# A change to a kernel

A Trainium2 kernel in raw Bass. Each change is traced through the code before it is run; then its result is given, and at the end why.

## The inputs

From the reference program:

~~~python
kernel_name = 'mk_flamingo_gated_d2_seqx_r4_41f237'
~~~

The reference program's inputs, by name, type and shape:

~~~text
x: float32 [2, 1024, 256]
ctx_1024: float32 [2, 77, 256]
fside_BxSxS2_0: float32 [2, 1024, 77]
g_xattn: float32 [2]
g_ffn: float32 [2]
L0_xattn_w_q: float32 [256, 256]
L0_xattn_w_k: float32 [256, 256]
L0_xattn_w_v: float32 [256, 256]
L0_xattn_w_o: float32 [256, 256]
L0_ffn_w1: float32 [1024, 256]
L0_ffn_w2: float32 [256, 1024]
L1_xattn_Wq: float32 [256, 256]
L1_xattn_bq: float32 [256]
L1_xattn_Wk: float32 [256, 256]
L1_xattn_bk: float32 [256]
L1_xattn_Wv: float32 [256, 256]
L1_xattn_bv: float32 [256]
L1_xattn_Wo: float32 [256, 256]
L1_xattn_bo: float32 [256]
L1_xattn_distance_scaling: float32 []
L1_ffn_router_w: float32 [8, 256]
L1_ffn_router_b: float32 [8]
L1_ffn_w1: float32 [8, 256, 1024]
L1_ffn_b1: float32 [8, 1024]
L1_ffn_w2: float32 [8, 1024, 256]
L1_ffn_b2: float32 [8, 256]
L1_ffn_gamma: float32 [256]
L1_ffn_beta: float32 [256]
~~~

## The kernel

This version passes the check below. Parts that the changes do not touch are left out, as marked.

~~~python
import numpy as np
from contextlib import ExitStack
import concourse.bass as bass
from concourse import mybir
F32, F16 = mybir.dt.float32, mybir.dt.float16
ALU = mybir.AluOpType
ACT = mybir.ActivationFunctionType
AX = mybir.AxisListType
B, S, D, H, KEYS, HID = 2, 1024, 256, 16, 77, 1024
HD = D // H
N = B * S
NT = N // 128
UR = 256
NU = N // UR
UPB = NU // B
DK = D // 128
FK = HID // 128
HH = H // 2
TPH = 5
KR = -(-HH * KEYS // TPH)
KC = KR * TPH
VW = HD + 1
VH0 = [t * KR // KEYS for t in range(TPH)]
VHN = [min(HH, ((t + 1) * KR - 1) // KEYS + 1) - VH0[t] for t in range(TPH)]
SLOTS = max(VHN)
SX = 16.0
SW = 16.0
SY = SX * SW
SK = 16.0
SSC = SY * SK / HD ** -0.5
SM = 1024.0
SV = 64.0
SONE = SV / SX
SHIFT = 8.0
MAGIC = 1.5 * 2.0 ** 23
EPS = 1e-5
def build(nc, io):
    es = ExitStack()
    with es:
        def sb(name, shape, dt=F32):
            return es.enter_context(nc.sbuf_tensor(name, shape, dt))
        def sem(name):
            return es.enter_context(nc.semaphore(name))
        id32 = sb("id32", [128, 128])
        id16 = sb("id16", [128, 128], F16)
# ... lines 46 to 54 left out
        wraw = {}
# ... lines 56 to 60 left out
        whl = {}
# ... lines 62 to 79 left out
        NSC = 5
# ... lines 81 to 99 left out
        xT = [sb(f"xT_{p}", [128, DK, N], F16) for p in ("hi", "lo")]
# ... lines 101 to 103 left out
        mT = sb("mT", [2 * H, 2, UR], F16)
# ... lines 105 to 110 left out
        xn = sb("xn", [128, 2, 2, D]); xnk = tw_raw[:, :, :].rearrange("p a (t d) -> p (a t) d", d=D)
        xq = sb("xq", [128, 2, 2, D], F16)
# ... lines 113 to 121 left out
        ps = [es.enter_context(nc.psum_tensor(f"ps{i}", [128, 512], F32)) for i in range(2)]
        psD2 = es.enter_context(nc.psum_tensor("psD", [128, 2, 512], F32))
        psBE = es.enter_context(nc.psum_tensor("psBE", [128, 2, 512], F32))
        psT = [es.enter_context(nc.psum_tensor(f"psT{i}", [128, 512], F32)) for i in range(2)]
        psQ, psG = ps
        psD = [psD2[:, i, :] for i in range(2)]
        def hps(n):
            return (psD2, psBE)[n % 2][:, :, :].rearrange("p b c -> p (b c)")
        def hTps(j):
            return (psT[0], psQ)[j][:, :].bitcast(F16)[:, 0:FK * 128].rearrange("p (c r) -> p c r", c=FK)
        def eps_(n):
            return (psD2[:, 0, :], psD2[:, 1, :], psBE[:, 0, :], psBE[:, 1, :])[n % 4]
# ... lines 134 to 151 left out
            def __init__(self, tag, names):
                self.s = {n: sem(f"{n}_{tag}") for n in names.split()}
            def __getitem__(self, n):
                return self.s[n]
        A = [Stage(f"a{l}", "pq pm pmT psc ppv poT pwo pxT qhi qlo mx ms mTc exp phi plo norm oTh oTl res app xn q1 xTh xTl")
             for l in (0, 1)]
        F = Stage("f0", "pm1 phT pm2 pxT gelu amax q1 hq hTc res xn xTh xTl")
        E = Stage("f1", "pm1 pm2 relu hhi hlo y var xgb out")
        L0 = Stage("l0", "xn pxT xTh xTl")
        C_ONES, C_ID, C_HMASK, C_SEL, C_VM, C_MIND, C_ID16, C_IDM, C_ALL = range(1, 10)
        def ge(eng, s, n):
            if n > 0:
                eng.wait_ge(s, n)
        def parts(tile, u):
            return [t[:, :, u * UR:(u + 1) * UR] for t in tile]
# ... lines 167 to 196 left out
        def _(pool):
            def link(i):
                n_pool[0] += 1
                i.then_inc(c_pool, 1)
                pool.wait_ge(c_pool, n_pool[0])
            def diag(t, v):
                link(nc.gpsimd.memset(t[:, :], 0.0))
                nc.gpsimd.affine_select(out=t[:, :], in_=t[:, :], compare_op=ALU.not_equal, fill=v, base=0,
                                        pattern=[[-1, 128]], channel_multiplier=1).then_inc(s_const, 1)
            def keys_low(l):
                pool.wait_ge(s_ks, l + 1)
                for c in range(DK):
                    for b in range(B):
                        i = nc.gpsimd.tensor_tensor(
                            kt[l][1][:, c, b, 0:HH * KEYS].rearrange("p (h k) -> p h k", h=HH),
                            ksp[1][:, c:c + 1, b * KEYS:(b + 1) * KEYS].to_broadcast([128, HH, KEYS]),
                            hmask[:, :].unsqueeze(2).to_broadcast([128, HH, KEYS]), ALU.mult)
                i.then_inc(s_ktl, 1)
            def rsqrt(n):
                pool.wait_ge(s_var, n + 1)
                nc.gpsimd.tensor_tensor(lns[:, n % 4, 1, :], lns[:, n % 4, 0, :], mhalf[:, :], ALU.pow).then_inc(s_rs, 1)
            nc.gpsimd.memset(epsc[:, 1:2], 1e-9)
            nc.gpsimd.memset(epsc[:, 3:4], MAGIC)
            def normalise(n, out, u, scale):
                rsqrt(n)
                g = lns[:, n % 4, :, :]
                pool.wait_ge(s_rs, n + 1)
                link(nc.gpsimd.tensor_tensor(g[:, 2, :], g[:, 1, :], g[:, 1, :], ALU.mult))
                link(nc.gpsimd.tensor_tensor(g[:, 3, :], g[:, 0, :], g[:, 2, :], ALU.mult))
                link(nc.gpsimd.tensor_scalar(g[:, 4, :], g[:, 3, :], -0.5 * scale, 1.5 * scale, ALU.mult, ALU.add))
                link(nc.gpsimd.tensor_tensor(g[:, 5, :], g[:, 4, :], g[:, 1, :], ALU.mult))
                link(nc.gpsimd.tensor_tensor(out, xs[:, 2 * u:2 * u + 2, :],
                                             mv[:, n % 4, :, 0:1].to_broadcast([128, 2, D]), ALU.subtract))
                return nc.gpsimd.tensor_tensor(out, out, g[:, 5, :].unsqueeze(2).to_broadcast([128, 2, D]), ALU.mult)
# ... lines 231 to 276 left out
            def plo_unit(l, u):
                a = A[l]
                for r in range(5):
                    n = 5 * u + r
                    pool.wait_ge(a["phi"], n + 1)
                    ge(pool, a["ppv"], 2 * (u - 1))
                    nc.gpsimd.tensor_tensor(pl[:, u % 2, 2 * r:2 * r + 2, :], p32[:, n % 4, :, :],
                                            ph[:, u % 2, 2 * r:2 * r + 2, :], ALU.subtract).then_inc(a["plo"], 1)
# ... lines 285 to 297 left out
            for u in range(NU):
                if u == 0:
                    pool.wait_ge(A[0]["xn"], 2 * NU)
                if u == 2:
                    pool.wait_ge(A[0]["psc"], 5 * NU)
                    keys_low(1)
                ge(pool, F["pxT"], u - 1)
                normalise(2 * NU + u, xn[:, u % 2, :, :], u, SX).then_inc(F["xn"], 1)
            pool.wait_ge(s_gsc, 3)
            pool.wait_ge(s_tw, 8)
            for s in range(NU + 3):
# ... lines 309 to 311 left out
                if 0 <= u < NU:
                    normalise(3 * NU + u, xnk[:, 2 * u:2 * u + 2, :], u, SX).then_inc(A[1]["xn"], 1)
            for u in range(NU):
                pool.wait_ge(A[1]["res"], u + 1)
# ... lines 316 to 321 left out
        def _(act):
# ... lines 323 to 334 left out
            def tables_kv(l):
# ... lines 336 to 345 left out
                ge(act, s_v, l)
                a_(v32[:, :, :], psD[1][0:KEYS, :].rearrange("p (b d) -> p b d", b=B), ACT.Copy, scale=SV).then_inc(s_v32, 1)
            def xT_hi(stage, u, bank=psT[1]):
                act.wait_ge(stage["pxT"], u + 1)
                a_(xT[0][:, :, u * UR:(u + 1) * UR], bank[:, :].rearrange("p (c r) -> p c r", c=DK),
                   ACT.Copy).then_inc(stage["xTh"], 1)
            act.wait_ge(s_const, C_ONES)
            a_(epsc[:, 0:1], epsc[:, 1:2], ACT.Copy)
            tables_kv(0)
            for u in (0, 1):
                w = "qo"[u]
                act.wait_ge(d_w[0, w], 16)
                a_(whl[0, w][0][:, :, :], wraw[0, w][:, :, :], ACT.Copy, scale=SW).then_inc(s_sph, 1)
                xT_hi(L0, u, psT[u])
            act.wait_ge(s_bc, 2)
            a_(gate[:, :], bc[:, 0:4], ACT.Tanh).then_inc(s_gate, 1)
            def setup(s, r):
                if s < 3 and r == (2 if s == 0 else 4):
                    xT_hi(L0, 2 * s + 2, psT[0])
                if s == 0 and r in (0, 2):
                    k = r // 2
                    raw, w, d = ((tw1_raw, tw1, d_tw1), (tw2_raw, tw2, d_tw2))[k]
                    act.wait_ge(d, 16)
                    a_(w[:, :, :], raw[:, :, :], ACT.Abs, accum_out=wsum[:, k:k + 1]).then_inc(s_abs, 1)
                if s in (3, 4) and r in (1, 2, 4, 5):
                    i = {1: 0, 2: 1, 4: 2, 5: 3}[r]
                    if s == 3 and i == 0:
                        act.wait_ge(s_ws, 1)
                        act.wait_ge(s_const, C_ALL)
                    k = s - 3
                    raw = tw_raw[:, k, i * 512:(i + 1) * 512]
                    a_(raw, raw, ACT.Identity, scale=wrs[:, k:k + 1], bias=epsc[:, 3:4]).then_inc(s_tr, 1)
                t = slice(r // 3 * NT // 2, (r // 3 + 1) * NT // 2)
                c = slice(r // 3 * N // 2, (r // 3 + 1) * N // 2)
                if s == 5 and r in (1, 4):
                    act.wait_ge(s_ln, 2)
                    act.wait_ge(s_gsc, 3)
                    a_(bN[:, t, :], distN[:, t, :], ACT.Copy, scale=dcol[:, 0:1])
                if s == 6 and r in (1, 4):
                    a_(bT[0][:, c], distT[:, c], ACT.Copy, scale=dcol[0:KEYS, 0:1]).then_inc(s_bt, 1)
                if s in (4, 5) and r == 3:
                    w = "qo"[s - 4]
                    act.wait_ge(d_w[1, w], 16)
                    a_(whl[1, w][0][:, :, :], wraw[1, w][:, :, :], ACT.Copy, scale=SW).then_inc(s_sph, 1)
            def expert_weights(s, r):
                raw, w, d = ((ew1_raw, ew1, d_ew1), (ew2_raw, ew2, d_ew2))[s - 2]
                if r == 1:
                    act.wait_ge(d, 16)
                n = w[0].shape[1] // 2
                i = r // 3
                a_(w[0][:, i * n:(i + 1) * n, :], raw[:, i * n:(i + 1) * n, :], ACT.Copy, scale=SW).then_inc(s_sph, 1)
            def attn_slot(l, s):
                a = A[l]
                u = s
                if u < NU:
                    act.wait_ge(a["pq"], u + 1)
                    ge(act, a["psc"], 5 * (u - 1))
                    for c in range(DK):
                        if l == 0:
                            i = a_(q[0][:, u % 2, c, :], psQ[:, c * UR:(c + 1) * UR], ACT.Copy)
                        else:
                            i = a_(q[0][:, u % 2, c, :], psQ[:, c * UR:(c + 1) * UR], ACT.Identity, bias=bqs[:, c:c + 1])
                    i.then_inc(a["qhi"], 1)
                u = s - 1
                if 0 <= u < NU:
                    act.wait_ge(a["pmT"], u + 1)
                    ge(act, a["psc"], 5 * (u - 1))
                    a_(mT[:, u % 2, :], psT[1][0:2 * H, 0:UR // 2].bitcast(F16), ACT.Copy).then_inc(a["mTc"], 1)
                u = s - 5
                if 0 <= u < NU:
                    if l == 0:
                        act.wait_ge(a["pxT"], u + 1)
                        a_(xT[0][:, :, u * UR:(u + 1) * UR],
                           psT[0][:, 0:256].bitcast(F16).rearrange("p (c r) -> p c r", c=DK),
                           ACT.Copy).then_inc(a["xTh"], 1)
                    else:
                        xT_hi(a, u, psT[0])
                for r in range(6):
                    if l == 0:
                        setup(s, r)
                    if l == 1 and s in (2, 3) and r in (1, 4):
                        expert_weights(s, r)
                    u = s - 1
                    n = 5 * u + r
                    if r < 5 and 0 <= u < NU:
                        act.wait_ge(a["psc"], n + 1)
                        ge(act, a["plo"], n - 3)
                        a_(p32[:, n % 4, :, :], psD[n % 2][0:KR, :].rearrange("p (t r) -> p t r", t=2),
                           ACT.Exp, scale=1.0 / SSC).then_inc(a["exp"], 1)
                    if r > 0 and 0 <= u < NU:
                        n -= 1
                        act.wait_ge(a["exp"], n + 1)
                        ge(act, a["ppv"], 2 * (u - 1))
                        a_(ph[:, u % 2, 2 * r - 2:2 * r, :], p32[:, n % 4, :, :], ACT.Copy).then_inc(a["phi"], 1)
                    u = s - 3
                    if r == 2 and 0 <= u < NU:
                        act.wait_ge(a["poT"], u + 1)
                        ge(act, a["pwo"], u - 1)
                        a_(oT[0][:, u % 2, :, :], psT[0][:, :].rearrange("p (c r) -> p c r", c=DK),
                           ACT.Copy).then_inc(a["oTh"], 1)
                    u = s - 4
                    if r == 5 and l == 0 and 0 <= u < NU:
                        act.wait_ge(a["xn"], 2 * u + 1)
                        for j in (0, 1):
                            i = a_(xn[:, u % 2, j, :], xn[:, u % 2, j, :], ACT.Identity, scale=am[:, 2, j:j + 1],
                                   bias=epsc[:, 3:4])
                        i.then_inc(a["q1"], 1)
            def ternary_first(s):
                f = F
                u = s
                if u < NU:
                    for j in (0, 1):
                        n = 2 * u + j
                        act.wait_ge(f["pm1"], n + 1)
                        if u > 0:
                            act.wait_ge(f["amax"], u)
                            act.wait_ge(f["q1"], 2 * u)
                        a_(h32[:, j, :], hps(n), ACT.Gelu, scale=dq1[:, n:n + 1]).then_inc(f["gelu"], 1)
                u = s - 1
                if 0 <= u < NU:
                    for j in (0, 1):
                        act.wait_ge(f["phT"], 2 * u + j + 1)
                        ge(act, f["pm2"], u - 1)
                        a_(hqT[:, u % 2, j, :, :], hTps(j), ACT.Copy).then_inc(f["hTc"], 1)
            def ternary_second(s):
                f = F
                u = s
                if u < NU:
                    for j in (0, 1):
                        n = 2 * u + j
                        act.wait_ge(f["amax"], u + 1)
                        ge(act, f["hq"], n - 1)
                        a_(hq1[:, j, :], h32[:, j, :], ACT.Identity, scale=ham[:, 2, j:j + 1], bias=epsc[:, 3:4]).then_inc(f["q1"], 1)
                u = s - 3
                if 0 <= u < NU:
                    xT_hi(f, u)
            def ternary_slot(s):
                ternary_first(s)
                ternary_second(s)
# ... lines 485 to 499 left out
            for s in range(NU + 2):
# ... lines 501 to 503 left out
                if s == 0:
                    act.wait_ge(d_dist, 32)
                    a_(distN[:, :, :], distN[:, :, :], ACT.Ln, bias=epsc[:, 1:2]).then_inc(s_ln, 1)
                    a_(distT[:, :], distT[:, :], ACT.Ln, bias=epsc[0:KEYS, 1:2]).then_inc(s_ln, 1)
                if s == NU:
                    tables_kv(1)
# ... lines 510 to 530 left out
        def _(dve):
            v = nc.vector
            def link(i):
                n_dve[0] += 1
                i.then_inc(c_dve, 1)
                dve.wait_ge(c_dve, n_dve[0])
            def stats(n, src, eps=EPS):
                for j in (0, 1):
                    i = v.bn_stats(st[:, n % 4, j, :], src[:, j, :])
                link(i)
                for j in (0, 1):
                    i = v.bn_aggr(mv[:, n % 4, j, :], st[:, n % 4, j, :])
                link(i)
                v.tensor_scalar(lns[:, n % 4, 0, :], mv[:, n % 4, :, 1], eps, None, ALU.add).then_inc(s_var, 1)
            def refine(n, scale):
                g = lns[:, n % 4, :, :]
                dve.wait_ge(s_rs, n + 1)
                link(v.tensor_tensor(g[:, 2, :], g[:, 1, :], g[:, 1, :], ALU.mult))
                link(v.tensor_tensor(g[:, 3, :], g[:, 0, :], g[:, 2, :], ALU.mult))
                link(v.tensor_scalar(g[:, 4, :], g[:, 3, :], -0.5 * scale, 1.5 * scale, ALU.mult, ALU.add))
                link(v.tensor_tensor(g[:, 5, :], g[:, 4, :], g[:, 1, :], ALU.mult))
                return g[:, 5, :]
            def apply(n, out, src, r):
                for j in (0, 1):
                    i = v.tensor_scalar(out[:, j, :], src[:, j, :], mv[:, n % 4, j, 0:1], r[:, j:j + 1],
                                        ALU.subtract, ALU.mult)
                return i
            def xT_lo(stage, u, bank=psT[1]):
                dve.wait_ge(stage["xTh"], u + 1)
                v.tensor_tensor(xT[1][:, :, u * UR:(u + 1) * UR], bank[:, :].rearrange("p (c r) -> p c r", c=DK),
                                xT[0][:, :, u * UR:(u + 1) * UR], ALU.subtract).then_inc(stage["xTl"], 1)
            def split_keys(l):
                dve.wait_ge(s_k32, l + 1)
                ge(dve, s_ktl, l)
                link(v.tensor_copy(ksp[0][:, :, :], k32[:, :, :]))
                v.tensor_tensor(ksp[1][:, :, :], k32[:, :, :], ksp[0][:, :, :], ALU.subtract).then_inc(s_ks, 1)
            def keys_high(l, i):
                c, b = divmod(i, B)
                if l == 1 and i == 0:
                    dve.wait_ge(A[0]["psc"], 5 * NU)
                v.tensor_tensor(kt[l][0][:, c, b, 0:HH * KEYS].rearrange("p (h k) -> p h k", h=HH),
                                ksp[0][:, c:c + 1, b * KEYS:(b + 1) * KEYS].to_broadcast([128, HH, KEYS]),
                                hmask[:, :].unsqueeze(2).to_broadcast([128, HH, KEYS]), ALU.mult).then_inc(s_kt, 1)
            def tables_v(l, step):
                if step == 0:
                    dve.wait_ge(s_v32, l + 1)
                    ge(dve, s_vop, 4 * l)
                    link(v.tensor_copy(vsp[0][:, :, 0:D], v32[:, :, :]))
                    v.tensor_tensor(vsp[1][:, :, 0:D], v32[:, :, :], vsp[0][:, :, 0:D], ALU.subtract).then_inc(s_v, 1)
                    return
                b, hf = divmod(step - 1, 2)
                dve.wait_ge(s_vop, 4 * l + step)
                for p in (0, 1):
                    src = psG[0:KR, p * 240:(p + 1) * 240].rearrange("p (t s d) -> p t s d", t=TPH, s=SLOTS)
                    i = v.tensor_tensor((vo, vlo)[p][l][:, b, hf, :, :, 0:HD], src,
                                        vm[:, :, :].unsqueeze(3).to_broadcast([KR, TPH, SLOTS, HD]), ALU.mult)
                i.then_inc(s_vo, 1)
                v.tensor_scalar(vo[l][:, b, hf, :, :, HD], vm[:, :, :], SM * SONE, None, ALU.mult).then_inc(s_vo, 1)
            def ln0_stats(u):
                dve.wait_ge(d_x[u], 16)
                stats(u, xs[:, 2 * u:2 * u + 2, :])
            def ln0_apply(u, r):
                ge(dve, L0["pxT"], u - 1)
                apply(u, xn[:, u % 2, :, :], xs[:, 2 * u:2 * u + 2, :], r).then_inc(L0["xn"], 1)
            def split_low(k, raw, hl):
                dve.wait_ge(s_sph, k)
                v.scalar_tensor_tensor(hl[1][:, :, :], raw[:, :, :], SW, hl[0][:, :, :],
                                       ALU.mult, ALU.subtract).then_inc(s_spl, 1)
# ... lines 599 to 614 left out
            def ln0_steps(s, r):
                u = 2 * s + 2 + r // 3
                if r % 3 == 2 and u + 2 < NU:
                    ln0_stats(u + 2)
                if r == (3 if s == 0 else 5):
                    xT_lo(L0, 2 * s + 2, psT[0])
            def small_columns(r):
                if r == 0:
                    dve.wait_ge(s_gate, 1)
                    dve.wait_ge(d_col, 16 * 6)
                    v.tensor_scalar(gsc[:, :], gate[:, :], 1.0 / SY, None, ALU.mult)
                    v.tensor_scalar(bqs[:, :], bq_c[:, :], SY, None, ALU.mult)
                    v.tensor_scalar(bks[:, :], bk_c[:, :], SK, None, ALU.mult)
                    v.tensor_scalar(b1s[:, :], b1_c[:, :], SX, None, ALU.mult)
                    link(v.tensor_scalar(dcol[:, :], bc[:, 4:5], -1.0, None, ALU.mult))
                    link(v.tensor_tensor(dcol[:, :], dcol[:, :], bc[:, 4:5], ALU.max))
                    v.tensor_scalar(dcol[:, :], dcol[:, :], -SX, None, ALU.mult).then_inc(s_gsc, 1)
                if r == 2:
                    v.tensor_scalar(gg[:, :], bc[:, NSC:NSC + D], gate[:, 3:4], None, ALU.mult)
                    v.tensor_scalar(gb[:, :], bc[:, NSC + D:], gate[:, 3:4], None, ALU.mult).then_inc(s_gsc, 1)
                if r == 5:
                    link(v.tensor_scalar(rows_s[:, :, :], rows_raw[:, :, :], SY, None, ALU.mult))
                    link(v.tensor_copy(rows[0][:, :, :], rows_s[:, :, :]))
                    v.tensor_tensor(rows[1][:, :, :], rows_s[:, :, :], rows[0][:, :, :], ALU.subtract).then_inc(s_gsc, 1)
            def ternary_scales():
                dve.wait_ge(s_wsp, 1)
                link(v.tensor_scalar(ws[:, :], psG[:, 0:2], 1.0 / (D * HID), EPS, ALU.mult, ALU.max))
                v.tensor_scalar(ws127[:, :], ws[:, :], 1.0 / 127.0, None, ALU.mult)
                v.reciprocal(wrs[:, :], ws[:, :]).then_inc(s_ws, 1)
            def ternary_round(k, i):
                raw, w = [t[:, :, :].rearrange("p c n -> p (c n)")[:, i * 512:(i + 1) * 512]
                          for t in ((tw1_raw, tw1), (tw2_raw, tw2))[k]]
                dve.wait_ge(s_tr, 4 * k + i + 1)
                link(v.tensor_scalar(raw, raw, MAGIC, 1.0, ALU.subtract, ALU.min))
                v.tensor_scalar(w, raw, -1.0, None, ALU.max).then_inc(s_tw, 1)
            def bias_low(i):
                c = slice(i * N // 2, (i + 1) * N // 2)
                dve.wait_ge(s_bt, i + 1)
                v.scalar_tensor_tensor(bT[1][:, c], distT[:, c], dcol[0:KEYS, 0:1], bT[0][:, c], ALU.mult,
                                       ALU.subtract).then_inc(s_bias, 1)
            def expert_weights_low(k, i):
                raw, w = ((ew1_raw, ew1), (ew2_raw, ew2))[k]
                c = slice(i * w[0].shape[1] // 2, (i + 1) * w[0].shape[1] // 2)
                dve.wait_ge(s_sph, 4 + 2 * k + i + 1)
                v.scalar_tensor_tensor(w[1][:, c, :], raw[:, c, :], SW, w[0][:, c, :], ALU.mult,
                                       ALU.subtract).then_inc(s_spl, 1)
            def quantise(l, u, step):
                a = A[l]
                if step == 3:
                    dve.wait_ge(a["app"], u + 1)
                    link(v.tensor_reduce(am[:, 0, :], xn[:, u % 2, :, :], AX.X, ALU.max, apply_absolute_value=True))
                elif step == 4:
                    link(v.tensor_scalar(am[:, 1, :], am[:, 0, :], EPS, None, ALU.max))
                    link(v.reciprocal(am[:, 3, :], am[:, 1, :]))
                    ge(dve, a["q1"], u)
                    v.tensor_scalar(dq1[:, 2 * u:2 * u + 2], am[:, 1, :], ws127[:, 0:1], None, ALU.mult)
                    v.tensor_scalar(am[:, 2, :], am[:, 3, :], 127.0, None, ALU.mult).then_inc(a["xn"], 1)
                elif step == 6:
                    dve.wait_ge(a["q1"], u + 1)
                    ge(dve, a["pxT"], u - 1)
                    v.tensor_scalar(xq[:, u % 2, :, :], xn[:, u % 2, :, :], MAGIC, None, ALU.subtract).then_inc(a["xn"], 1)
            def attn_slot(l, s, guess0):
                a = A[l]
                u = s
                if u < NU:
                    dve.wait_ge(a["qhi"], u + 1)
                    for c in range(DK):
                        if l == 0:
                            i = v.tensor_tensor(q[1][:, u % 2, c, :], psQ[:, c * UR:(c + 1) * UR], q[0][:, u % 2, c, :], ALU.subtract)
                        else:
                            i = v.scalar_tensor_tensor(q[1][:, u % 2, c, :], psQ[:, c * UR:(c + 1) * UR], bqs[:, c:c + 1],
                                                       q[0][:, u % 2, c, :], ALU.add, ALU.subtract)
                    i.then_inc(a["qlo"], 1)
                u = s - 5
                if l == 1 and 0 <= u < NU:
                    xT_lo(a, u, psT[0])
                for r in range(6):
                    j, k = divmod(r, 3)
                    if s < NU:
                        n = 6 * s + r
                        hn = (6, 6, 4)[k]
                        dve.wait_ge(a["pm"], n + 1)
# ... lines 697 to 700 left out
                    if r == 2 and 0 <= u < NU:
                        dve.wait_ge(a["oTh"], u + 1)
                        v.tensor_tensor(oT[1][:, u % 2, :, :], psT[0][:, :].rearrange("p (c r) -> p c r", c=DK),
                                        oT[0][:, u % 2, :, :], ALU.subtract).then_inc(a["oTl"], 1)
                    if l == 0 and s < 3:
                        ln0_steps(s, r)
                    if l == 0 and 0 <= s - 4 < NU:
                        quantise(l, s - 4, r)
                    if l == 0 and s == 1 and r in (0, 2, 5):
                        small_columns(r)
                    if s == 1 and 1 <= r < 5:
                        if l == 0 and r == 1:
                            dve.wait_ge(s_const, C_VM)
                        tables_v(l, r)
                    if l == 0 and s in (4, 5) and 1 <= r < 5:
                        ternary_round(s - 4, r - 1)
                    if l == 0 and s == 7 and r in (1, 4):
                        bias_low(r // 3)
                    if l == 0 and s in (5, 6) and r == 1:
                        split_low(s - 2, wraw[1, "qo"[s - 5]], whl[1, "qo"[s - 5]])
                    if l == 1 and s in (3, 4) and r in (2, 5):
                        expert_weights_low(s - 3, r // 3)
                u = s
                if u < NU:
                    dve.wait_ge(a["mx"], 6 * u + 6)
                    ge(dve, a["pmT"], u - 1)
                    link(v.tensor_scalar(m32[:, :, :], mx[:, u % 2, :, :], 1.0 / SM, -SHIFT * SSC / SM, ALU.mult, ALU.add))
                    link(v.tensor_copy(mhl[:, u % 2, :, 0:H], m32[:, :, :]))
                    v.tensor_tensor(mhl[:, u % 2, :, H:2 * H], m32[:, :, :], mhl[:, u % 2, :, 0:H], ALU.subtract).then_inc(a["ms"], 1)
                if l == 0 and 0 <= s - 4 < NU:
                    quantise(l, s - 4, 6)
                u = s - 3
                if 0 <= u < NU:
                    x_u = xs[:, 2 * u:2 * u + 2, :]
                    dve.wait_ge(a["pwo"], u + 1)
                    v.scalar_tensor_tensor(x_u, psG[:, :].rearrange("p (j d) -> p j d", j=2), gsc[:, l:l + 1], x_u,
                                           ALU.mult, ALU.add).then_inc(a["res"], 1)
# ... lines 738 to 743 left out
                        dve.wait_ge(a["ppv"], 2 * u + j + 1)
                        ge(dve, a["poT"], u - 1)
                        bank = psBE[:, j, 0:H * VW].rearrange("p (h c) -> p h c", c=VW)
                        link(v.reciprocal(rec[:, j, :], bank[:, :, HD]))
                        v.tensor_tensor(o32[:, u % 2, j, :].rearrange("p (h d) -> p h d", h=H), bank[:, :, 0:HD],
                                        rec[:, j, :].unsqueeze(2).to_broadcast([128, H, HD]), ALU.mult).then_inc(a["norm"], 1)
            def ternary_first(s):
                f = F
                u = s
                if u < NU:
                    g = ham
                    for j in (0, 1):
                        n = 2 * u + j
                        dve.wait_ge(f["gelu"], n + 1)
                        i = v.tensor_reduce(g[:, 0, j:j + 1], h32[:, j, :], AX.X, ALU.max, apply_absolute_value=True)
                    link(i)
                    link(v.tensor_scalar(g[:, 1, :], g[:, 0, :], EPS, None, ALU.max))
                    link(v.reciprocal(g[:, 3, :], g[:, 1, :]))
                    ge(dve, f["q1"], 2 * u)
                    v.tensor_scalar(dq2[:, 2 * u:2 * u + 2], g[:, 1, :], ws127[:, 1:2], gate[:, 2:3], ALU.mult, ALU.mult)
                    v.tensor_scalar(g[:, 2, :], g[:, 3, :], 127.0, None, ALU.mult).then_inc(f["amax"], 1)
# ... lines 765 to 787 left out
            def ternary_slot(s):
                ternary_first(s)
                ternary_second(s)
# ... lines 791 to 852 left out
        def _(pe):
            mm, tr = nc.tensor.matmul, nc.tensor.transpose
            def x_transposes(src, done, bank=psT[1]):
                for j in (0, 1):
                    for c in range(DK):
                        i = tr(bank[:, c * UR + j * 128:c * UR + j * 128 + 128], src[:, j, c * 128:(c + 1) * 128], id32[:, :])
                i.then_inc(done, 1)
# ... lines 860 to 880 left out
            def tables_vo(l, k):
                b, hf = divmod(k, 2)
                if k == 0:
                    pe.wait_ge(s_v, l + 1)
                    if l == 0:
                        pe.wait_ge(s_bc, 2)
                    else:
                        pe.wait_ge(F["res"], NU)
                else:
                    pe.wait_ge(s_vo, 8 * l + 2 * k - 1)
                for p in (0, 1):
                    for t in range(TPH):
                        h0 = hf * HH + VH0[t]
                        i = mm(psG[0:KR, p * 240 + t * 48:p * 240 + t * 48 + 48], sel[:, t * KR:(t + 1) * KR],
                               vsp[p][:, b, h0 * HD:(h0 + SLOTS) * HD], start=(p == 0 and t == 0), stop=(p == 1 and t == TPH - 1))
                i.then_inc(s_vop, 1)
            def ln0_transposes(u):
                pe.wait_ge(L0["xn"], u + 1)
                if u > 1:
                    pe.wait_ge(L0["xTh"], u)
                    pe.wait_ge(L0["xTl"], u)
                x_transposes(xn[:, u % 2, :, :], L0["pxT"], psT[1] if u == 1 else psT[0])
# ... lines 903 to 909 left out
            def scores(l, u, r):
                a, b = A[l], u // UPB
                if r == 0:
                    pe.wait_ge(a["qhi"], u + 1)
                    pe.wait_ge(a["qlo"], u + 1)
                    pe.wait_ge(a["mTc"], u + 1)
                    if u == 0:
                        pe.wait_ge(s_v32, l + 1)
                        pe.wait_ge(s_ktl, l + 1)
                n = 5 * u + r
                ge(pe, a["exp"], n - 1)
                for k in (0, 1):
                    hf, t = divmod(2 * r + k, TPH)
                    o = psD[n % 2][0:KR, k * UR:(k + 1) * UR]
                    c = slice(t * KR, (t + 1) * KR)
                    mm(o, mind[:, hf, c], mT[:, u % 2, :], start=(k == 0), stop=False)
                    if l == 1:
                        for p in (0, 1):
                            mm(o, sel[:, c], bT[p][:, u * UR:(u + 1) * UR], start=False, stop=False)
                    mm(o, kt[l][0][:, hf, b, c], q[0][:, u % 2, hf, :], start=False, stop=False)
                    mm(o, kt[l][0][:, hf, b, c], q[1][:, u % 2, hf, :], start=False, stop=False)
                    i = mm(o, kt[l][1][:, hf, b, c], q[0][:, u % 2, hf, :], start=False, stop=(k == 1))
                i.then_inc(a["psc"], 1)
            def maxima(l, u, r):
                a, b = A[l], u // UPB
                j, k = divmod(r, 3)
                n = 6 * u + r
                if r == 0:
                    pe.wait_ge(a["qhi"], u + 1)
                    if u == 0:
                        pe.wait_ge(s_kt, 4 * l + 4)
                ge(pe, a["mx"], n - 1)
                if r < 2:
                    ge(pe, a["norm"], 2 * u - 4)
                hn = (6, 6, 4)[k]
                first = True
                if l == 1:
                    mm(psBE[:, n % 2, 0:hn * KEYS], idm[:, :],
                       bN[:, 2 * u + j:2 * u + j + 1, :].to_broadcast([128, hn, KEYS]), start=True, stop=False)
                    first = False
                for hf, c0, c1, o0 in (((0, 0, 6, 0),), ((0, 6, 8, 0), (1, 0, 4, 2)), ((1, 4, 8, 0),))[k]:
                    i = mm(psBE[:, n % 2, o0 * KEYS:(o0 + c1 - c0) * KEYS], q[0][:, u % 2, hf, j * 128:(j + 1) * 128],
                           kt[l][0][:, hf, b, c0 * KEYS:c1 * KEYS], start=first, stop=(k != 1 or hf == 1))
                    first = False
                i.then_inc(a["pm"], 1)
            def values(l, u):
# ... lines 956 to 959 left out
                pe.wait_ge(a["plo"], 5 * u + 5)
                pe.wait_ge(a["mx"], min(6 * (u + 3), 6 * NU))
                for j in (0, 1):
                    rows_ = slice(j * 128, (j + 1) * 128)
# ... lines 964 to 976 left out
            def project(l, u):
                a = A[l]
                pe.wait_ge(a["oTh"], u + 1)
                pe.wait_ge(a["oTl"], u + 1)
                ge(pe, a["res"], u)
                w = whl[l, "o"]
# ... lines 983 to 994 left out
                i.then_inc(a["pwo"], 1)
            def queries(l, u):
                a = A[l]
                ge(pe, a["qhi"], u)
                ge(pe, a["qlo"], u)
                xh, xl = parts(xT, u)
                w = whl[l, "q"]
                for c in range(DK):
                    for k in range(DK):
                        for x_, w_ in ((xh, 0), (xl, 0), (xh, 1)):
                            i = mm(psQ[:, c * UR:(c + 1) * UR], w[w_][:, k, c * 128:(c + 1) * 128], x_[:, k, :],
                                   start=(c == 0 and k == 0 and x_ is xh and w_ == 0), stop=(c == k == DK - 1 and w_ == 1))
                i.then_inc(a["pq"], 1)
            def outputs_transposed(l, u):
                a = A[l]
                if not 0 <= u < NU:
                    return
                if l == 0 and u == 0:
                    pe.wait_ge(L0["xTl"], NU)
                pe.wait_ge(a["norm"], 2 * u + 2)
                ge(pe, a["xTh"], u - 1)
                if l == 1:
                    ge(pe, a["xTl"], u - 1)
                ge(pe, a["oTh"], u)
                ge(pe, a["oTl"], u)
                for j in (0, 1):
                    for c in range(DK):
                        i = tr(psT[0][:, c * UR + j * 128:c * UR + j * 128 + 128],
                               o32[:, u % 2, j, c * 128:(c + 1) * 128], id32[:, :])
                i.then_inc(a["poT"], 1)
            def attn_slot(l, s):
                    a = A[l]
                    if s < NU:
                        before(l, s)
                        queries(l, s)
                    u = s - 1
                    if 0 <= u < NU:
                        pe.wait_ge(a["ms"], u + 1)
                        ge(pe, a["mTc"], u)
                        if l == 1 and u < 2:
                            pe.wait_ge(F["xTl"], NU - 1 + u)
                        if l == 0 and u == 0:
                            pe.wait_ge(s_const, C_ID16)
                            pe.wait_ge(L0["xTl"], 2)
                        for j in (0, 1):
                            i = tr(psT[1][0:2 * H, j * 64:(j + 1) * 64].bitcast(F16), mhl[:, u % 2, j, :], id16[:, :])
                        i.then_inc(a["pmT"], 1)
                    u = s - 5
                    if 0 <= u < NU:
                        pe.wait_ge(a["xn"], (2 if l == 0 else 1) * (u + 1))
                        ge(pe, a["xTh"], u)
                        if l == 1:
                            ge(pe, a["xTl"], u)
                        if l == 0:
                            ge(pe, F["hTc"], 2 * (s - NU - 2) - 1)
                            for j in (0, 1):
                                for c in range(DK):
                                    i = tr(psT[0][:, (c * UR + j * 128) // 2:(c * UR + j * 128) // 2 + 64].bitcast(F16),
                                           xq[:, u % 2, j, c * 128:(c + 1) * 128], id16[:, :])
                            i.then_inc(a["pxT"], 1)
                        else:
                            x_transposes(xnk[:, 2 * u:2 * u + 2, :], a["pxT"], psT[0])
                    for r in range(6):
                        if r < 5 and 0 <= s - 1 < NU:
                            scores(l, s - 1, r)
                        if s < NU:
                            maxima(l, s, r)
                        if r == 1:
                            outputs_transposed(l, s - 3)
                        if s == 1 and 1 <= r < 5:
                            tables_vo(l, r - 1)
                        if l == 0 and s < 3 and r == (1 if s == 0 else 3):
                            ln0_transposes(2 * s + 2)
                    if 0 <= s - 3 < NU:
                        if s == 3 and l == 0:
                            pe.wait_ge(s_spl, 2)
                            pe.wait_ge(s_ws, 1)
                        project(l, s - 3)
                    if 0 <= s - 2 < NU:
                        values(l, s - 2)
                    if l == 0 and s < 3:
                        ln0_transposes(2 * s + 3)
            def before(l, u):
                pe.wait_ge((L0, F)[l]["xTl"], u + 1)
                if u == 0:
                    pe.wait_ge(s_spl, (1, 4)[l])
                    if l == 0:
                        pe.wait_ge(s_bc, 1)
                    else:
                        pe.wait_ge(s_const, C_ALL)
                        pe.wait_ge(s_bias, 2)
                        pe.wait_ge(F["hTc"], 2 * NU)
                        pe.wait_ge(F["gelu"], 2 * NU)
                if u == 2 and l == 0:
                    pe.wait_ge(s_abs, 2)
                    pe.wait_ge(s_vo, 8)
                    mm(psG[:, 0:2], ones32[:, :], wsum[:, :], start=True, stop=True).then_inc(s_wsp, 1)
            def ternary_first(s):
                f = F
                if s == 0:
                    pe.wait_ge(s_tw, 8)
                    pe.wait_ge(A[0]["norm"], 2 * NU)
                    pe.wait_ge(s_k32, 2)
                    pe.wait_ge(s_v32, 2)
                if s == 2:
                    pe.wait_ge(A[0]["res"], NU)
                u = s
                if u < NU:
                    for j in (0, 1):
                        n = 2 * u + j
                        pe.wait_ge(A[0]["xTh"], u + 1)
                        ge(pe, f["gelu"], n - 1)
                        for c in (0, 1):
                            for k in range(DK):
                                i = mm(hps(n)[:, c * 512:(c + 1) * 512], xT[0][:, k, n * 128:(n + 1) * 128],
                                       tw1[:, k, c * 512:(c + 1) * 512], start=(k == 0), stop=(k == DK - 1))
                        i.then_inc(f["pm1"], 1)
                u = s - 1
                if 0 <= u < NU:
                    for j in (0, 1):
                        n = 2 * u + j
                        pe.wait_ge(f["hq"], n + 1)
                        pe.wait_ge(A[0]["xTh"], min(u + 6, NU))
                        ge(pe, f["hTc"], 2 * u - 1 + j)
                        for c in range(FK):
                            i = tr(hTps(j)[:, c, :], hq[:, u % 2, j, c * 128:(c + 1) * 128], id16[:, :])
                        i.then_inc(f["phT"], 1)
            def ternary_second(s):
                f = F
                u = s - 2
                if 0 <= u < NU:
                    pe.wait_ge(f["hTc"], 2 * u + 2)
                    ge(pe, f["res"], u)
                    for j in (0, 1):
# ... lines 1129 to 1133 left out
                if 0 <= u < NU:
                    pe.wait_ge(f["xn"], u + 1)
                    pe.wait_ge(A[0]["xTh"], NU)
                    ge(pe, f["xTh"], u)
                    ge(pe, f["xTl"], u)
                    x_transposes(xn[:, u % 2, :, :], f["pxT"])
            def ternary_slot(s):
                ternary_first(s)
                ternary_second(s)
            def expert_slot(s):
# ... lines 1144 to 1150 left out
                if u < NU:
                    xh, xl = parts(xT, u)
                    pe.wait_ge(A[1]["xTl"], u + 1)
                    for r in range(4):
                        n = 4 * u + r
# ... lines 1156 to 1202 left out
_OUT = ((B, S, D), "float32")
def kernel(**inputs):
# ... lines 1205 to 1225 left out
    io = {k: nc.dram_tensor(f"in_{k}", v.shape, mybir.dt.from_np(v.dtype), kind="ExternalInput").ap()
          for k, v in arrays.items()}
    io["out"] = nc.dram_tensor("out_0", (N, D), F32, kind="ExternalOutput").ap()
# ... lines 1229 to 1232 left out
~~~

## The check

Each version is built for the chip and then run in the instruction-level simulator with its race detector on. The run must end, and the outputs must be finite and agree with the reference within bounds. A version can fail by a data race, a semaphore race, a deadlock, NaN or inf, wrong values, a read of memory that it has not written, or a refusal by the build. The simulator fills memory that was never written with NaN and refuses most reads of bytes that still belong to an earlier tile.

## Change 1, to the kernel above

~~~diff
--- before.py
+++ after.py
@@ -396,6 +396,11 @@
                 a_(w[0][:, i * n:(i + 1) * n, :], raw[:, i * n:(i + 1) * n, :], ACT.Copy, scale=SW).then_inc(s_sph, 1)
             def attn_slot(l, s):
                 a = A[l]
+                u = s - 1
+                if 0 <= u < NU:
+                    act.wait_ge(a["pmT"], u + 1)
+                    ge(act, a["psc"], 5 * (u - 1))
+                    a_(mT[:, u % 2, :], psT[1][0:2 * H, 0:UR // 2].bitcast(F16), ACT.Copy).then_inc(a["mTc"], 1)
                 u = s
                 if u < NU:
                     act.wait_ge(a["pq"], u + 1)
@@ -406,20 +411,6 @@
                         else:
                             i = a_(q[0][:, u % 2, c, :], psQ[:, c * UR:(c + 1) * UR], ACT.Identity, bias=bqs[:, c:c + 1])
                     i.then_inc(a["qhi"], 1)
-                u = s - 1
-                if 0 <= u < NU:
-                    act.wait_ge(a["pmT"], u + 1)
-                    ge(act, a["psc"], 5 * (u - 1))
-                    a_(mT[:, u % 2, :], psT[1][0:2 * H, 0:UR // 2].bitcast(F16), ACT.Copy).then_inc(a["mTc"], 1)
-                u = s - 5
-                if 0 <= u < NU:
-                    if l == 0:
-                        act.wait_ge(a["pxT"], u + 1)
-                        a_(xT[0][:, :, u * UR:(u + 1) * UR],
-                           psT[0][:, 0:256].bitcast(F16).rearrange("p (c r) -> p c r", c=DK),
-                           ACT.Copy).then_inc(a["xTh"], 1)
-                    else:
-                        xT_hi(a, u, psT[0])
                 for r in range(6):
                     if l == 0:
                         setup(s, r)
@@ -443,13 +434,22 @@
                         ge(act, a["pwo"], u - 1)
                         a_(oT[0][:, u % 2, :, :], psT[0][:, :].rearrange("p (c r) -> p c r", c=DK),
                            ACT.Copy).then_inc(a["oTh"], 1)
-                    u = s - 4
-                    if r == 5 and l == 0 and 0 <= u < NU:
+                    u = s - 5
+                    if r == 1 and l == 0 and 0 <= u < NU:
                         act.wait_ge(a["xn"], 2 * u + 1)
                         for j in (0, 1):
                             i = a_(xn[:, u % 2, j, :], xn[:, u % 2, j, :], ACT.Identity, scale=am[:, 2, j:j + 1],
                                    bias=epsc[:, 3:4])
                         i.then_inc(a["q1"], 1)
+                u = s - 5
+                if 0 <= u < NU:
+                    if l == 0:
+                        act.wait_ge(a["pxT"], u + 1)
+                        a_(xT[0][:, :, u * UR:(u + 1) * UR],
+                           psT[0][:, 0:256].bitcast(F16).rearrange("p (c r) -> p c r", c=DK),
+                           ACT.Copy).then_inc(a["xTh"], 1)
+                    else:
+                        xT_hi(a, u, psT[0])
             def ternary_first(s):
                 f = F
                 u = s
@@ -660,19 +660,28 @@
                                        ALU.subtract).then_inc(s_spl, 1)
             def quantise(l, u, step):
                 a = A[l]
-                if step == 3:
+                if step == 0:
                     dve.wait_ge(a["app"], u + 1)
                     link(v.tensor_reduce(am[:, 0, :], xn[:, u % 2, :, :], AX.X, ALU.max, apply_absolute_value=True))
-                elif step == 4:
                     link(v.tensor_scalar(am[:, 1, :], am[:, 0, :], EPS, None, ALU.max))
                     link(v.reciprocal(am[:, 3, :], am[:, 1, :]))
                     ge(dve, a["q1"], u)
                     v.tensor_scalar(dq1[:, 2 * u:2 * u + 2], am[:, 1, :], ws127[:, 0:1], None, ALU.mult)
                     v.tensor_scalar(am[:, 2, :], am[:, 3, :], 127.0, None, ALU.mult).then_inc(a["xn"], 1)
-                elif step == 6:
+                else:
                     dve.wait_ge(a["q1"], u + 1)
                     ge(dve, a["pxT"], u - 1)
                     v.tensor_scalar(xq[:, u % 2, :, :], xn[:, u % 2, :, :], MAGIC, None, ALU.subtract).then_inc(a["xn"], 1)
+            def later_stages(l, s):
+                if l == 0 and 4 <= s < 8:
+                    for i in (0, 1):
+                        ternary_round(*divmod(2 * (s - 4) + i, 4))
+                if l == 0 and s in (5, 6):
+                    split_low(s - 2, wraw[1, "qo"[s - 5]], whl[1, "qo"[s - 5]])
+                if l == 0 and s in (7, 8):
+                    bias_low(s - 7)
+                if l == 1 and 3 <= s < 7:
+                    expert_weights_low(*divmod(s - 3, 2))
             def attn_slot(l, s, guess0):
                 a = A[l]
                 u = s
@@ -685,9 +694,6 @@
                             i = v.scalar_tensor_tensor(q[1][:, u % 2, c, :], psQ[:, c * UR:(c + 1) * UR], bqs[:, c:c + 1],
                                                        q[0][:, u % 2, c, :], ALU.add, ALU.subtract)
                     i.then_inc(a["qlo"], 1)
-                u = s - 5
-                if l == 1 and 0 <= u < NU:
-                    xT_lo(a, u, psT[0])
                 for r in range(6):
                     j, k = divmod(r, 3)
                     if s < NU:
@@ -704,22 +710,14 @@
                                         oT[0][:, u % 2, :, :], ALU.subtract).then_inc(a["oTl"], 1)
                     if l == 0 and s < 3:
                         ln0_steps(s, r)
-                    if l == 0 and 0 <= s - 4 < NU:
-                        quantise(l, s - 4, r)
+                    if l == 0 and r == 3 and 0 <= s - 5 < NU:
+                        quantise(l, s - 5, 1)
                     if l == 0 and s == 1 and r in (0, 2, 5):
                         small_columns(r)
                     if s == 1 and 1 <= r < 5:
                         if l == 0 and r == 1:
                             dve.wait_ge(s_const, C_VM)
                         tables_v(l, r)
-                    if l == 0 and s in (4, 5) and 1 <= r < 5:
-                        ternary_round(s - 4, r - 1)
-                    if l == 0 and s == 7 and r in (1, 4):
-                        bias_low(r // 3)
-                    if l == 0 and s in (5, 6) and r == 1:
-                        split_low(s - 2, wraw[1, "qo"[s - 5]], whl[1, "qo"[s - 5]])
-                    if l == 1 and s in (3, 4) and r in (2, 5):
-                        expert_weights_low(s - 3, r // 3)
                 u = s
                 if u < NU:
                     dve.wait_ge(a["mx"], 6 * u + 6)
@@ -728,7 +726,7 @@
                     link(v.tensor_copy(mhl[:, u % 2, :, 0:H], m32[:, :, :]))
                     v.tensor_tensor(mhl[:, u % 2, :, H:2 * H], m32[:, :, :], mhl[:, u % 2, :, 0:H], ALU.subtract).then_inc(a["ms"], 1)
                 if l == 0 and 0 <= s - 4 < NU:
-                    quantise(l, s - 4, 6)
+                    quantise(l, s - 4, 0)
                 u = s - 3
                 if 0 <= u < NU:
                     x_u = xs[:, 2 * u:2 * u + 2, :]
@@ -747,6 +745,10 @@
                         link(v.reciprocal(rec[:, j, :], bank[:, :, HD]))
                         v.tensor_tensor(o32[:, u % 2, j, :].rearrange("p (h d) -> p h d", h=H), bank[:, :, 0:HD],
                                         rec[:, j, :].unsqueeze(2).to_broadcast([128, H, HD]), ALU.mult).then_inc(a["norm"], 1)
+                u = s - 5
+                if l == 1 and 0 <= u < NU:
+                    xT_lo(a, u, psT[0])
+                later_stages(l, s)
             def ternary_first(s):
                 f = F
                 u = s
@@ -1005,6 +1007,25 @@
                             i = mm(psQ[:, c * UR:(c + 1) * UR], w[w_][:, k, c * 128:(c + 1) * 128], x_[:, k, :],
                                    start=(c == 0 and k == 0 and x_ is xh and w_ == 0), stop=(c == k == DK - 1 and w_ == 1))
                 i.then_inc(a["pq"], 1)
+            def input_transposed(l, u):
+                a, s = A[l], u + 5
+                if not 0 <= u < NU:
+                    return
+                ge(pe, a["oTh"], min(s - 2, NU))
+                ge(pe, a["oTl"], min(s - 2, NU))
+                pe.wait_ge(a["xn"], (2 if l == 0 else 1) * (u + 1))
+                ge(pe, a["xTh"], u)
+                if l == 1:
+                    ge(pe, a["xTl"], u)
+                if l == 0:
+                    ge(pe, F["hTc"], 2 * (s - NU - 2) - 1)
+                    for j in (0, 1):
+                        for c in range(DK):
+                            i = tr(psT[0][:, (c * UR + j * 128) // 2:(c * UR + j * 128) // 2 + 64].bitcast(F16),
+                                   xq[:, u % 2, j, c * 128:(c + 1) * 128], id16[:, :])
+                    i.then_inc(a["pxT"], 1)
+                else:
+                    x_transposes(xnk[:, 2 * u:2 * u + 2, :], a["pxT"], psT[0])
             def outputs_transposed(l, u):
                 a = A[l]
                 if not 0 <= u < NU:
@@ -1024,9 +1045,6 @@
                 i.then_inc(a["poT"], 1)
             def attn_slot(l, s):
                     a = A[l]
-                    if s < NU:
-                        before(l, s)
-                        queries(l, s)
                     u = s - 1
                     if 0 <= u < NU:
                         pe.wait_ge(a["ms"], u + 1)
@@ -1039,21 +1057,9 @@
                         for j in (0, 1):
                             i = tr(psT[1][0:2 * H, j * 64:(j + 1) * 64].bitcast(F16), mhl[:, u % 2, j, :], id16[:, :])
                         i.then_inc(a["pmT"], 1)
-                    u = s - 5
-                    if 0 <= u < NU:
-                        pe.wait_ge(a["xn"], (2 if l == 0 else 1) * (u + 1))
-                        ge(pe, a["xTh"], u)
-                        if l == 1:
-                            ge(pe, a["xTl"], u)
-                        if l == 0:
-                            ge(pe, F["hTc"], 2 * (s - NU - 2) - 1)
-                            for j in (0, 1):
-                                for c in range(DK):
-                                    i = tr(psT[0][:, (c * UR + j * 128) // 2:(c * UR + j * 128) // 2 + 64].bitcast(F16),
-                                           xq[:, u % 2, j, c * 128:(c + 1) * 128], id16[:, :])
-                            i.then_inc(a["pxT"], 1)
-                        else:
-                            x_transposes(xnk[:, 2 * u:2 * u + 2, :], a["pxT"], psT[0])
+                    if s < NU:
+                        before(l, s)
+                        queries(l, s)
                     for r in range(6):
                         if r < 5 and 0 <= s - 1 < NU:
                             scores(l, s - 1, r)
@@ -1061,6 +1067,8 @@
                             maxima(l, s, r)
                         if r == 1:
                             outputs_transposed(l, s - 3)
+                        if r == 4:
+                            input_transposed(l, s - 5)
                         if s == 1 and 1 <= r < 5:
                             tables_vo(l, r - 1)
                         if l == 0 and s < 3 and r == (1 if s == 0 else 3):
~~~

### Trace

1. The diff, hunk by hunk.
- ACT `attn_slot`: the `mT` copy (psT[1], waits `pmT`, `psc`; increments `mTc`) moves ahead of the `qhi` copies.
- ACT: the `xTh` copy out of psT[0] (waits `pxT`) moves from before the r loop to after it.
- ACT: `q1` goes from unit s-4 at r == 5 to unit s-5 at r == 1.
- DVE `quantise`: steps 3 and 4 merge into step 0 (`app`, `am`, `dq1`, `xn`); step 6 becomes the else branch (`q1`, `pxT`, `xq`, `xn`).
- DVE: `later_stages` is new and gathers `ternary_round`, `split_low`, `bias_low` and `expert_weights_low`, called at the end of a slot.
- DVE `attn_slot`: layer 1 `xT_lo` moves to the slot end; `quantise(l, s - 5, 1)` sits at r == 3 and `quantise(l, s - 4, 0)` after the loop.
- PE: `input_transposed` is new (psT[0], waits `oTh`, `oTl`, `xn`, `xTh`, `xTl`, `hTc`; increments `pxT`).
- PE `attn_slot`: the `pmT` transposes go ahead of `queries`, the block for s-5 at the slot top is removed, and `input_transposed(l, s - 5)` is called at r == 4.

2. The `mT` move. PE slot s now starts with `pe.wait_ge(a["ms"], u + 1)` for u = s-1. For s = 1, `ms` reaches 1 at the end of DVE slot 0, which needs `mx` 6 from maxima that PE issued in slot 0. ACT slot 1 waits `pmT` >= 1, then `pq` >= 2, the same order as the PE's. In slot 2, PE's `ge(pe, a["mTc"], u)` wants 1, given by ACT slot 1. Overwriting `mT[:, u % 2]` for u = 2 waits `psc` 5, reached by PE slot 1's scores. Layer 0's psT[1] was last read by the `L0` copies of unit 1, and `pe.wait_ge(L0["xTl"], 2)` stands before the first write. This hunk closes for layer 0.

3. The quantise chain for unit 0. DVE slot 4, after the loop: `dve.wait_ge(a["app"], 1)`, links through `am`, then `xn` = 1. ACT slot 5 at r == 1 waits `xn` >= 2*0+1 = 1, then increments `q1` to 1. DVE slot 5 at r == 3 waits `q1` >= 1 and raises `xn` to 2. Then, after that loop, `quantise(0, 1, 0)` waits `q1` >= 1 before rewriting `am[:, 2, :]`, and `xn` becomes 3. For unit 7 the pair falls in slots 11 and 12. Do the DVE queues run layer 0 slot 12? The driver lines are left out, so that is not settled. The lines that increment `app` are also left out.

4. `later_stages` at layer 0. Slot 4 runs `ternary_round(0, 0)` and `(0, 1)`, waiting `s_tr` 1 and 2, made by ACT slot 3 in `setup`. Slot 7 runs (1, 2) and (1, 3), waiting 7 and 8, made by ACT slot 4. Each index from 0 to 7 occurs once. `split_low(3, ...)` in slot 5 waits `s_sph` 3, from ACT slot 4 r == 3; `split_low(4, ...)` in slot 6 waits 4, from slot 5. `bias_low` in slots 7 and 8 waits `s_bt` 1 and 2 from ACT slot 6. Layer 1: slots 3 to 6 give `expert_weights_low` (0,0), (0,1), (1,0), (1,1), while ACT makes them in slots 2 and 3, waits 5 to 8. These close.

5. psT[0] at layer 0 is shared by `outputs_transposed` (r == 1), the `oTh`/`oTl` reads (r == 2), and now `input_transposed` (r == 4). Does the half-bank write race those reads? In slot 5 the new waits are `oTh` and `oTl` >= min(3, 8) = 3, that is, units 0 to 2. Unit 2 is the one written at r == 1, so both readers are done. That direction closes.

6. The other direction: what guards `outputs_transposed` against the xTh read of psT[0]? The unchanged lines there are `pe.wait_ge(a["norm"], 2 * u + 2)`, `ge(pe, a["xTh"], u - 1)`, and for layer 1 `ge(pe, a["xTl"], u - 1)`. With u = s-3 the required value is s-4. In the old order the transposes of unit s-5 came at the slot top, so `xTh` could become s-4 before r == 1. In the new order they come at r == 4 of the same slot.
- Slot 3: u = 0, the count is -1, and `ge` issues no wait.
- Slot 4: u = 1, the count is 0, no wait.
- Slot 5: u = 2, the count is 1, so PE waits `A[0]["xTh"]` >= 1 at r == 1.

7. Who can raise `A[0]["xTh"]` to 1? Its printed increment is the ACT copy at the end of `attn_slot(0, 5)`, u = 0, behind `act.wait_ge(a["pxT"], u + 1)`, i.e. `pxT` >= 1. `L0["xTh"]` and `F["xTh"]` are other semaphores. `A[0]["pxT"]` comes from `i.then_inc(a["pxT"], 1)` in `input_transposed(0, 0)`. Its call is `if r == 4: input_transposed(l, s - 5)` in PE slot 5, behind the r == 1 wait in the same instruction stream. Could the semaphore wait be bypassed? The wait instruction sits in PE's own stream; the Trainium skill gives TensorE only a pull-ahead of LDWEIGHTS, with matmuls in program order, and that cannot let the sequencer pass a wait. PE slot 5 r == 1 therefore needs ACT's `xTh`, ACT's `xTh` needs `pxT`, and `pxT` needs PE slot 5 r == 4. This cycle has no exit.

8. Does ACT also stop before its `xTh` copy? In slot 5, r == 2, it waits `a["poT"]` >= 3, which is the increment that `outputs_transposed(0, 2)` would give after its blocked wait. ACT stops there, DVE stops at `oTh` >= 3, and PE stands at `xTh` >= 1. NU = 2048/256 = 8, so slot 5 is an ordinary middle slot that always runs. Even with the `oTh` chain ignored, the `pxT` cycle of step 7 stands.

9. Layer 1 has the same shape: in slot 5, `ge(pe, a["xTh"], 1)` and `ge(pe, a["xTl"], 1)` precede `input_transposed(1, 0)` at r == 4, and DVE's `xT_lo` now comes at the slot end. It is never reached. No printed line before slot 5 shows an unordered access: unit 0's `xn` is read behind `app`, and psT[0] is held by `L0["xTh"]` and `L0["xTl"]`, then by `oTh`/`oTl`. New operands keep their engines and shapes, so no space or legality question arises.

10. Weighing. The unit 7 question in step 3 is open, but it lies later. The cycle in slot 5 of layer 0 holds on every schedule and comes first. The forecast is that PE, ACT and DVE stop in slot 5, with PE on `xTh` >= 1 and no instruction left able to raise it: a deadlock.

Verdict before the run: it deadlocks (chance of passing: 3 in 100).

### Result

The version deadlocked.

~~~text
DeadlockException: Deadlock detected!
simulate(): machine quiescent with 11 timeline(s) still parked — deadlock:
  Core 0: ACT waits for PE, PE waits for ACT.
  Core 0: ACT is stuck at I-1116 (EventSemaphore, just before kernel.py:424): psc_a0 (Sem159) is 22 and must be >= 23. PE I-4363 (Matmult, kernel.py:933) would add 1, but comes 12 instructions after I-4350, where PE is stuck; 17 more instructions would add to it.
  Core 0: PE is stuck at I-4350 (EventSemaphore, just before kernel.py:1043): xTh_a0 (Sem179) is 0 and must be >= 1. ACT I-1145 (Activation, kernel.py:448) would add 1, but comes 19 instructions after I-1116, where ACT is stuck; 7 more instructions would add to it.
  Core 0: PL is stuck at I-353 (EventSemaphore, just before kernel.py:283): phi_a0 (Sem170) is 21 and must be >= 22. ACT I-1120 (Activation, kernel.py:430) would add 1, but comes 3 instructions after I-1116, where ACT is stuck; 18 more instructions would add to it.
  Core 0: DVE is stuck at I-2272 (TensorReduce, kernel.py:703): pm_a0 (Sem157) is 32 and must be >= 33. PE I-4365
~~~

## Trying a fix

Steps 6 and 7 found it: PE holds at `xTh_a0` 0, needing 1, while ACT at `psc_a0` 22, needing 23, cannot reach its increment. The message is cut after DVE's `pm_a0`. The guard must count only unit `u - 3`: `u - 2`, for step 9's `xTl` too.

~~~diff
--- before.py
+++ after.py
@@ -1034,7 +1034,7 @@
                     pe.wait_ge(L0["xTl"], NU)
                 pe.wait_ge(a["norm"], 2 * u + 2)
-                ge(pe, a["xTh"], u - 1)
+                ge(pe, a["xTh"], u - 2)
                 if l == 1:
-                    ge(pe, a["xTl"], u - 1)
+                    ge(pe, a["xTl"], u - 2)
                 ge(pe, a["oTh"], u)
                 ge(pe, a["oTl"], u)
~~~

In slot s the guard now asks for s - 5 copies, all fed by transposes up to slot s - 1, so the cycle opens. Those are also all the earlier reads of `psT[0]`, so no overwrite becomes unordered. The next increment follows the wait through `pxT`. What remains is hidden: the driver must run DVE slot 12 of layer 0, and the left-out `app` lines must suit the later quantise steps. A pass is expected. Chance of passing: 83 in 100.

The patched version passed the check.

The pass confirms that the cycle is gone and that no later deadlock or race appears in the simulator; the patched version was not run on a chip. The patch cures the fault, adds no order and gives up no part of the change. The `xTl` line was not tested alone.

Two phrases need correcting. "count only unit `u - 3`": `u - 2` counts units 0 to u-3. "all the earlier reads of `psT[0]`": the `oT` reads are held by `ge(pe, a["oTh"], u)` and `ge(pe, a["oTl"], u)`. The forecast rested on left-out lines, both for DVE slot 12 of layer 0 and for `app`.

## Why change 1 failed

The deciding rule comes from the code: a wait cannot be met where its increment depends, directly or through another engine, on an instruction behind it in its own stream. In the passing kernel the s-5 block stood at the PE slot top, ahead of the r == 1 wait, so `u - 1` = s-4 matched the transposes already issued. The Trainium skill's page on debugging hangs lists unsatisfiable waits as a cause, so a chip would hang too.

The trace in hindsight. The forecast was right. Steps 6 and 7 decided it, and the run bears them out.

Step 8 is false twice. "ACT stops there", meaning `poT` >= 3, is wrong: the `psc` wait comes earlier in the same r == 2 trip, so ACT stops at `psc_a0` >= 23 with 22. "DVE stops at `oTh` >= 3" is wrong: the `pm` wait opens the trip, and DVE stops at `pm_a0` >= 33 with 32. Neither changes the cycle.

Step 3 left open, on left-out driver lines, whether DVE runs slot 12 of layer 0 and where `app` rises. The patched version's pass shows that in the simulator DVE runs that slot and the `app` waits are met; it does not show where `app` rises. The layer 1 hang of step 9 was not run; the patched version has no such cycle, its `xTl` count being lowered too.

To carry over. When a block that feeds a semaphore moves later within a pipelined slot, recount every wait on that semaphore, direct or through another engine, that now precedes the block on the same queue. A shared buffer's reuse guard must cover the last use issued before it, and must ask for nothing that depends on an instruction behind it.
